# A change to a kernel

A Trainium2 kernel in Tile. Each change is traced through the code before it is run; then its result is given, and at the end why.

## The inputs

From the reference program:

~~~python
kernel_name = 'mk_gnn_resnorm_d1_gnn_r8_99b27d'
_drawn_inputs = setup_inputs
def setup_inputs(seed: int=0):
    np.random.seed(seed)
    _w = jnp.asarray
    def _rec_inputs():
        import jax
        import jax.numpy as jnp
        _gk = jax.random.key(seed)
        x = -0.0003713 + 1 * jax.random.normal(jax.random.fold_in(_gk, 1), (6250, 128), jnp.float32)
        _s = jax.random.randint(jax.random.fold_in(_gk, 2), (100000,), 0, 6250, jnp.int32)
        _d = jax.random.randint(jax.random.fold_in(_gk, 3), (100000,), 0, 6250, jnp.int32)
        _loop = jnp.arange(6250, dtype=jnp.int32)
        src = jnp.concatenate([_s, _d, _loop])
        dst = jnp.concatenate([_d, _s, _loop])
        _o = jnp.argsort(dst, stable=True)
        src = src[_o]
        dst = dst[_o]
        edge_attr_128 = 5.93493e-05 + 1.00006 * jax.random.normal(jax.random.fold_in(_gk, 11), (206250, 128), jnp.float32)
        return (x, src, dst, edge_attr_128)
    x, src, dst, edge_attr_128 = _rec_inputs()
    def _L0_gnn_setup():
        import jax, jax.numpy as jnp
        import numpy as np
        N_NODES = 12500
        N_EDGES = 75000
        HIDDEN = 128
        key = jax.random.key(seed)
        ks = jax.random.split(key, 12)
        s = 0.05
        x = jax.random.normal(ks[0], (N_NODES, HIDDEN), dtype=jnp.float32)
        edge_index = jax.random.randint(ks[1], (2, N_EDGES), 0, N_NODES, dtype=jnp.int64)
        edge_features = jax.random.normal(ks[2], (N_EDGES, HIDDEN), dtype=jnp.float32)
        global_feat = jax.random.normal(ks[3], (1, HIDDEN), dtype=jnp.float32)
        W_c = jax.random.normal(ks[4], (3 * HIDDEN, HIDDEN), dtype=jnp.float32) * s
        b_c = jnp.zeros((HIDDEN,), dtype=jnp.float32)
        W1 = jax.random.normal(ks[5], (HIDDEN, HIDDEN), dtype=jnp.float32) * s
        b1 = jnp.zeros((HIDDEN,), dtype=jnp.float32)
        W2 = jax.random.normal(ks[6], (HIDDEN, HIDDEN), dtype=jnp.float32) * s
        b2 = jnp.zeros((HIDDEN,), dtype=jnp.float32)
        W3 = jax.random.normal(ks[7], (HIDDEN, HIDDEN), dtype=jnp.float32) * s
        b3 = jnp.zeros((HIDDEN,), dtype=jnp.float32)
        return {'x': x, 'edge_index': edge_index, 'edge_features': edge_features, 'global_feat': global_feat, 'W_c': W_c, 'b_c': b_c, 'W1': W1, 'b1': b1, 'W2': W2, 'b2': b2, 'W3': W3, 'b3': b3}
    _L0_gnn_all = _L0_gnn_setup()
    _L0_gnn_in = {k: v for k, v in _L0_gnn_all.items() if k in ('global_feat', 'W_c', 'b_c', 'W1', 'b1', 'W2', 'b2', 'W3', 'b3')}
    del _L0_gnn_all
    return {'x': x, 'src': src, 'dst': dst, 'edge_attr_128': edge_attr_128, 'L0_gnn_global_feat': _L0_gnn_in['global_feat'], 'L0_gnn_W_c': _L0_gnn_in['W_c'], 'L0_gnn_b_c': _L0_gnn_in['b_c'], 'L0_gnn_W1': _L0_gnn_in['W1'], 'L0_gnn_b1': _L0_gnn_in['b1'], 'L0_gnn_W2': _L0_gnn_in['W2'], 'L0_gnn_b2': _L0_gnn_in['b2'], 'L0_gnn_W3': _L0_gnn_in['W3'], 'L0_gnn_b3': _L0_gnn_in['b3']}
def setup_inputs(seed=0):
    import zlib
    import numpy as np
    out = dict(_drawn_inputs(seed))
    spreads = {'L0_gnn_b_c': (0.0, 0.8),
     'L0_gnn_b1': (0.0, 0.8),
     'L0_gnn_b2': (0.0, 0.303),
     'L0_gnn_b3': (0.0, 0.1)}
    factors = {}
    for name, (base, spread) in spreads.items():
        noise = np.random.default_rng([zlib.crc32(name.encode()), seed]).standard_normal(out[name].shape)
        drawn = base * np.exp(spread * noise) if base else spread * noise
        out[name] = jnp.asarray(drawn.astype(out[name].dtype))
    for name, factor in factors.items():
        out[name] = (out[name] * factor).astype(out[name].dtype)
    return out
~~~

## The kernel

This version passes the check below. Parts that the changes do not touch are left out, as marked.

~~~python
from contextlib import ExitStack
import concourse.bass as bass
import concourse.tile as tile
from concourse import mybir
from concourse._compat import with_exitstack
F32 = mybir.dt.float32
BF16 = mybir.dt.bfloat16
I32 = mybir.dt.int32
I16 = mybir.dt.int16
U8 = mybir.dt.uint8
AF = mybir.ActivationFunctionType
ALU = mybir.AluOpType
DVE = mybir.EngineType.DVE
PSUM = bass.MemoryType.PSUM
P = 128
BL = 209
# ... lines 17 to 20 left out
LOAD_COLS = 6
PN = 102
STEP = 16
QUAD = 4
PAIRS = LOAD_COLS // 2
THREE = 3
# ... lines 27 to 29 left out
SOONER = 6
LOAD_CHUNKS = 6
PLACES = 2
FILL = 4
ROW = 136
SETS = 6
FILL_BUCKETS = 5
LATE_BUFS = 8
JOINED = 5
HALF = 4
EACH = 3
COPIES = EACH
EARLY = ()
SCATTER, ADDED = 1.3, 1.87
LOADED, CODED, COMPARED, GATHERED, SETTLED = 34.0, 21.0, 17.5, 14.0, 10.5
NAMED, EQUALLED, SUMMED, READY, NUMBERED = 20.0, 17.5, 14.0, 10.5, 7.5
FIRST = 24.0
LEAD = 0
SHARE = 2
PREP, SUM, FILLED = 0.85, 0.97, 0.6
# ... lines 50 to 55 stand in the diff
BANKS = 3
TABLES = 6
LANES = 12
SYNC = mybir.DependencyInfo(mybir.DependencyClass.Sync, mybir.DependencyReason.DATA)
NO_SYNC = mybir.DependencyInfo(mybir.DependencyClass.NoSync, mybir.DependencyReason.SCHED_ONLY)
@with_exitstack
def kernel_body(
    ctx: ExitStack,
    tc: tile.TileContext,
    x: bass.AP,
    src: bass.AP,
    edge_attr: bass.AP,
    global_feat: bass.AP,
    w_c: bass.AP,
    b_c: bass.AP,
    w1: bass.AP,
    b1: bass.AP,
    w2: bass.AP,
    b2: bass.AP,
    w3: bass.AP,
    b3: bass.AP,
    out: bass.AP,
):
    nc = tc.nc
    N, D = x.shape
    E = edge_attr.shape[0]
    assert D == P and E >= P
    NB = -(-N // BL)
    TB = sum(g[1] for g in GROUPS)
    NC = 2 * TB
    KB = QUAD * (NB + 1)
    assert E >= PN * NC and all(2 * g[1] % QUAD == 0 for g in GROUPS)
    assert NB * STEP <= 500 and KB <= P
    E0 = PN * NC
    T, R = divmod(E - E0, P)
    TC = T + (R > 0)
    W = D + 1
    groups = []
    s0 = c0 = 0
    for n, (size, pairs, chunks, end) in enumerate(GROUPS):
        s1 = s0 + pairs
        c1 = min(TC, c0 + size)
        groups.append((c0, c1, chunks, end, s0, s1))
# ... lines 99 to 101 left out
    rows_of = [((NB - 1) * chunks + end) * P for _, _, chunks, end, _, _ in groups]
    assert all(r <= 1 << 16 for r in rows_of)
    B_MAX = max(g[5] - g[4] for g in groups)
    Q_MAX = 2 * B_MAX // QUAD
    assert Q_MAX <= 128
    const = ctx.enter_context(tc.tile_pool(name="const", bufs=1))
# ... lines 108 to 111 left out
    ones_h = const.tile([P, P], BF16, name="ones_h")
# ... lines 113 to 115 left out
    weight_i = const.tile([P, 1], I32, name="weight_i")
# ... lines 117 to 119 left out
    sums_t = const.tile([P, NB * BL], F32, name="sums_t")
    most_of = const.tile([KB, 3 * G], F32, name="most_of")
    many_i = const.tile([1, 1], I32, name="many_i")
# ... lines 123 to 147 left out
    def rows_dma(out, in_):
        for _ in range(2):
            if put["todo"]:
                put["todo"].pop(0)()
# ... lines 152 to 154 left out
    def node_rows_of(pool, n0, n, bufs=2, load=None):
# ... lines 156 to 163 left out
    rows_p = ctx.enter_context(tc.tile_pool(name="rows", bufs=ROWS))
    sets_p = ctx.enter_context(tc.tile_pool(name="sets", bufs=1))
    with ExitStack() as phase:
        sort_p = phase.enter_context(tc.tile_pool(name="sort", bufs=5))
        pairs_in = phase.enter_context(tc.tile_pool(name="pairs_in", bufs=2))
        per = phase.enter_context(tc.tile_pool(name="per", bufs=2))
        keep = phase.enter_context(tc.tile_pool(name="keep", bufs=1))
        chunks_p = phase.enter_context(tc.tile_pool(name="chunks", bufs=8))
        own_p = phase.enter_context(tc.tile_pool(name="own", bufs=4))
        hots = phase.enter_context(tc.tile_pool(name="hots", bufs=4))
        ps = phase.enter_context(tc.tile_pool(name="ps", bufs=1, space=PSUM))
        both_ps = ps.tile([P, 4 * P], F32, name="both_ps")
        iota_ps, slot_ps, twice_ps = (both_ps[:, a:a + w] for a, w in (
            (0, BL), (2 * P, P), (3 * P, P)))
        def shared():
            nc.gpsimd.iota(iota_f, pattern=[[1, BL + 1]], base=0, channel_multiplier=0,
                           allow_small_or_imprecise_dtypes=True)
            nc.gpsimd.iota(part_f, pattern=[[0, 1]], base=0, channel_multiplier=1,
# ... lines 182 to 184 left out
            v.memset(ones_h, 1.0)
            v.memset(most_of, 0.0)
            v.memset(zero_c, 0.0)
            v.tensor_scalar(weight_i, part_f, 63.0, None, op0=ALU.add)
# ... lines 189 to 194 left out
        src_i = keep.tile([P, TC], I32, name="src_i")
# ... lines 196 to 201 left out
        pair_i = keep.tile([PN, NC], I32, name="pair_i")
        pair_block = keep.tile([PN, NC], BF16, name="pair_block")
        pair_low = pair_i.bitcast(F32)
        by_slot = keep.tile([P, P], F32, name="by_slot")
        rank_h = keep.tile([PN, PN], BF16, name="rank_h")
        unit_h = keep.tile([KB, KB], BF16, name="unit_h")
        lower_h = keep.tile([KB, KB], BF16, name="lower_h")
# ... lines 209 to 212 left out
        quad_of = keep.tile([KB, 2, QUAD], F32, name="quad_of")
        twice = keep.tile([P, P], F32, name="twice")
        half_p = keep.tile([P, 1], F32, name="half_p")
        def code_of(g):
            return float(BL * (G - 1 - g) + 1)
        def scratch(name):
            return per.tile([P, STEP * (NB + 1)], F32, name=name, bufs=1)
# ... lines 220 to 229 left out
        def own_nodes(c0, c1):
            part, node, wrap = whole_nodes(src_i[:, c0:c1], c1 - c0)
            part_i = wrap.bitcast(I32)
            nc.vector.tensor_scalar(part_i, part, 1, None, op0=ALU.add)
            low_i = node.bitcast(I32)
# ... lines 235 to 239 left out
        def node_codes(g):
            _, _, _, _, s0, s1 = groups[g]
            if s1 > s0:
                a, b = 2 * s0, 2 * s1
                part, node, wrap = whole_nodes(pair_i[:, a:b], b - a)
                quot_i = wrap.bitcast(I32)
                block = pair_block[:, a:b]
                over = scratch("third")[:PN, :b - a]
                nc.vector.tensor_scalar(quot_i, part, 1.0 / BL, 0.5 / BL - 0.5, op0=ALU.mult,
                                        op1=ALU.add)
                nc.vector.scalar_tensor_tensor(node, quot_i, -float(BL), part,
                                               op0=ALU.mult, op1=ALU.add)
# ... lines 252 to 254 left out
                nc.vector.scalar_tensor_tensor(node, block, float(BL), node,
                                               op0=ALU.mult, op1=ALU.add)
                nc.vector.tensor_sub(block, quot_i, block)
                nc.vector.tensor_scalar(pair_low[:, a:b], node, code_of(g), None, op0=ALU.add)
# ... lines 259 to 262 left out
        def fill_rows(g):
# ... lines 264 to 272 left out
            def some(b0, b1):
# ... lines 274 to 283 left out
                rows = places[place][b0 * room * P:b1 * room * P, :].rearrange(
                    "(b r) c -> b r c", b=b1 - b0)[:, room * P - tail:, :]
                sync_dma(rows.rearrange("b (p k) c -> p b (k c)", k=k),
                         fill[:, :k * ROW].unsqueeze(1).to_broadcast([P, b1 - b0, k * ROW]))
            def last():
                k = end_tail // P
                r1 = (NB - 1) * room * P + end_room * P
                sync_dma(places[place][r1 - end_tail:r1, :].rearrange("(p k) c -> p (k c)", k=k),
                         fill[:, :k * ROW])
            return [lambda b=b: some(b, min(NB - 1, b + FILL_BUCKETS))
                    for b in range(first, NB - 1, FILL_BUCKETS)] + [last]
        slot_of, pair_of = {}, {}
        slots_done, pairs_done = set(), set()
        def positions(g):
            _, _, room, end_room, s0, s1 = groups[g]
            steps = []
            sets = range(0, 2 * (s1 - s0), STEP)
            quads = 2 * (s1 - s0) // QUAD
            def size(t):
                return min(STEP, 2 * (s1 - s0) - t)
            def per_set(t):
                return size(t) // QUAD
            got = {}
            own = {}
            def opened():
                if sets:
                    slot_of[g] = per.tile([P, 2 * B_MAX], F32, name="slot", bufs=3)
                    pair_of[g] = per.tile([P, B_MAX], I32, name="pair", bufs=3)
                    own["evens"] = per.tile([KB, Q_MAX], BF16, name="evens", bufs=2)
                    own["starts"] = per.tile([KB, Q_MAX], F32, name="starts", bufs=2)
                    own["earlier"] = per.tile([KB, Q_MAX], F32, name="earlier", bufs=1)
            steps.append(opened)
            in_set, small_of = {}, {}
            def whole(t):
# ... lines 318 to 354 stand in the diff
                    part_f[:KB],
# ... lines 356 to 361 stand in the diff
                for q in range(per_set(t)):
                    nc.tensor.matmul(
                        pr[:, q * QUAD * NB:(q + 1) * QUAD * NB], ones_h[:KB, :PN],
                        spread[:, q].rearrange("k (t b) -> k t b", b=NB + 1)[:, :, :NB],
                        start=False, stop=(q == per_set(t) - 1))
            def slot_set(t):
                nc.vector.tensor_reduce(
                    slot_of[g][:PN, t:t + size(t)],
                    small_of.pop(t)[:PN, :size(t) * NB].rearrange("p (t b) -> p t b", b=NB),
                    axis=mybir.AxisListType.X, op=ALU.max)
                slots_done.update((g, t + c) for c in range(size(t)))
            def all_sets():
                small = whole(ps.tile([P, 4, P], F32, name="small", bufs=2))
                small_of["all"] = small
                nc.tensor.matmul(small[:KB, :quads], same_h, own["evens"][:, :quads],
                                 start=True, stop=True)
                nc.tensor.matmul(small[:KB, 128:128 + quads], earlier_h, own["evens"][:, :quads],
                                 start=True, stop=True)
            def all_sets2():
                small = small_of["all"]
                total = per.tile([KB, Q_MAX], F32, name="total", bufs=1)
                base = per.tile([KB, 1], F32, name="base")
                here = own["earlier"][:, :quads]
                nc.vector.tensor_tensor_scan(total[:, :quads], ones[:KB, :quads],
                                             small[:KB, :quads], 0.0, op0=ALU.mult, op1=ALU.add)
                nc.vector.tensor_sub(here, total[:, :quads], small[:KB, :quads])
                nc.vector.tensor_add(here, here, small_of.pop("all")[:KB, 128:128 + quads])
                less = per.tile([KB, 1], F32, name="less")
                full = per.tile([KB, Q_MAX], F32, name="full", bufs=1)[:, :quads]
                nc.vector.tensor_scalar(less, bucket_of[:, 2:3], float((room - end_room) * P), None,
                                        op0=ALU.mult)
                nc.vector.scalar_tensor_tensor(full, here, less, own["evens"][:, :quads],
                                               op0=ALU.add, op1=ALU.add)
                nc.vector.tensor_scalar(full, full, float(room * P) + 0.5, FAR,
                                        op0=ALU.is_gt, op1=ALU.mult)
                nc.vector.scalar_tensor_tensor(
                    base, bucket_of[:, 0:1], float(room * P), bucket_of[:, 1:2],
                    op0=ALU.mult, op1=ALU.add)
                nc.vector.scalar_tensor_tensor(
                    here, here, base, own["starts"][:, :quads], op0=ALU.add, op1=ALU.subtract)
                nc.vector.tensor_max(here, here, full)
                own["total"] = total
            def goals():
                goal = whole(ps.tile([P, 4, P], F32, name="small", bufs=2))
                small_of["goals"] = goal
                nc.tensor.matmul(goal[:KB, 128:128 + quads], minus, own["earlier"][:, :quads],
                                 start=True, stop=True)
            def all_sets3():
                last = own["total"][:, quads - 1:quads]
                much = per.tile([KB, 1], F32, name="much")
                nc.vector.scalar_tensor_tensor(
                    much, bucket_of[:, 2:3], float((room - end_room) * P), last,
                    op0=ALU.mult, op1=ALU.add)
                nc.vector.tensor_scalar(most_of[:, 3 * g:3 * g + 1], much, float(room * P) + 0.5,
                                        None, op0=ALU.is_gt)
                nc.vector.tensor_reduce(much, own["starts"][:, :quads],
# ... lines 418 to 420 left out
                if g < len(TAILS):
                    tail, end_tail = tails_of(g)
                    least, end_least = room * P - tail, end_room * P - end_tail
                    nc.vector.scalar_tensor_tensor(
                        much, bucket_of[:, 2:3], float(least - end_least), last,
                        op0=ALU.mult, op1=ALU.add)
                    nc.vector.tensor_add(much, much, bucket_of[:, 1:2])
                    nc.vector.tensor_scalar(most_of[:, 3 * g + 2:3 * g + 3], much,
                                            float(least) - 0.5, None, op0=ALU.is_lt)
            def goals3():
                by = small_of.pop("goals")[:KB, 128:128 + quads]
                half_i = per.tile([KB, 3, Q_MAX], I32, name="half_i", bufs=1)
                jump = per.tile([KB, Q_MAX, 2, QUAD], BF16, name="jump")
                nc.vector.tensor_scalar(half_i[:, 0, :quads], by, 0.5, None, op0=ALU.mult)
                nc.vector.tensor_scalar(half_i[:, 1, :quads], half_i[:, 0, :quads], 8, None,
                                        op0=ALU.arith_shift_right)
                nc.vector.tensor_scalar(half_i[:, 2, :quads], half_i[:, 0, :quads], 255, None,
                                        op0=ALU.bitwise_and)
                for h in range(2):
                    nc.vector.tensor_tensor(
                        jump[:, :quads, h],
                        quad_of[:, h].unsqueeze(1).to_broadcast([KB, quads, QUAD]),
                        half_i[:, 1 + h, :quads].unsqueeze(2).to_broadcast([KB, quads, QUAD]),
                        op=ALU.mult)
# ... lines 445 to 451 stand in the diff
                    own["starts"][:, q0:q0 + per_set(t)].unsqueeze(2).to_broadcast([KB, per_set(t), P]),
# ... lines 453 to 482 stand in the diff
            at_step(end + 1 + 2 * APART, (0, goals))
# ... lines 484 to 491 stand in the diff
            return steps
        def reduce_steps(g):
            _, _, room, end_room, _, _ = groups[g]
            src_rows = places[place_of[g]]
            loads = []
            for b in range(NB):
                count = room if b < NB - 1 else end_room
                parts = -(-count // LOAD_CHUNKS)
                cuts = [count * k // parts for k in range(parts + 1)]
                loads += [(b, lo, hi, hi == count) for lo, hi in zip(cuts, cuts[1:])]
            halves = []
            for i, (b, lo, hi, last) in enumerate(loads):
                n = -(-(hi - lo) // HALF)
                cuts = [(hi - lo) * k // n for k in range(n + 1)]
                halves += [(i, a, e) for a, e in zip(cuts, cuts[1:])]
            chunks, hots_of, parts_of = {}, {}, {}
            def load(i):
                b, lo, hi, _ = loads[i]
                t = chunks_p.tile([P, LOAD_CHUNKS, ROW], F32, name="chunks")
                chunks[i] = t
# ... lines 512 to 526 left out
            def product(n):
                i, a, e = halves[n]
                b, lo, hi, last = loads[i]
                t, hot = chunks[i], hots_of.pop(n)
                if b % 2 == 0 and lo + a == 0:
                    while len(pending) > SUMS - 1:
                        add()
                    parts_of[b // 2] = ps.tile([P, 2, BL], F32, name="part", bufs=SUMS)
# ... lines 535 to 538 left out
                if e == hi - lo:
                    del chunks[i]
                    if last and (b % 2 == 1 or b == NB - 1):
                        pending.append((b // 2, n))
            def add():
                k, _ = pending.pop(0)
                part = parts_of.pop(k)
                here = sums_t[:, 2 * k * BL:min(NB, 2 * k + 2) * BL]
# ... lines 547 to 559 left out
            for n in range(len(halves)):
                def one(n=n):
# ... lines 562 to 567 left out
                    if pending and n >= pending[0][1] + BEHIND:
                        add()
                steps.append(one)
            def end():
                while pending:
                    add()
            steps.append(end)
            return steps
        def node_rows():
            steps = []
            def flat():
                return ps.tile([P, 4, P], F32, name="small", bufs=2)
            def combine():
                turn = per.tile([P, 2, D], F32, name="turn", bufs=1)
                small = flat()
                nc.tensor.matmul(small[:, 0, :1], wc_sb[:, 2, :], cols[:, 3:4],
                                 start=True, stop=True)
                nc.vector.tensor_add(c_bias, small[:, 0, :1], cols[:, 0:1])
                small = flat()
                for k in range(2):
                    nc.tensor.transpose(small[:, k, :], wc_sb[:, k, :], ident)
                nc.vector.tensor_copy(turn, small[:, :2, :])
                small = flat()
                for k in range(2):
                    nc.tensor.matmul(small[:, k, :], turn[:, k, :], w_sb["w1"],
                                     start=True, stop=True)
                nc.vector.tensor_copy(fold, small[:, :2, :])
            def biases():
                small = flat()
                nc.tensor.matmul(small[:, 0, :1], w_sb["w1"], c_bias, start=True, stop=True)
                nc.vector.tensor_add(z_bias, small[:, 0, :1], cols[:, 1:2])
                nc.vector.tensor_scalar(neg_b2, cols[:, 2:3], -1.0, None, op0=ALU.mult)
                b2_all = per.tile([P, P], F32, name="b2_all", bufs=1)
                nc.vector.tensor_scalar(b2_all, ones, cols[:, 2:3], None, op0=ALU.mult)
                small = flat()
                nc.tensor.matmul(small[:, 0, :], ones[:1, :], b3_row, start=True, stop=False)
                nc.tensor.matmul(small[:, 0, :], b2_all, w_sb["w3"], start=False, stop=True)
                nc.vector.tensor_copy(b3_all, small[:, 0, :])
# ... lines 606 to 609 left out
            def fetch(b0):
                n0, n1 = span(b0)
                of[b0] = node_rows_of(per, n0, n1 - n0)
            def turn(b0):
                turned = flat()
                x_sb = of.pop(b0)
# ... lines 616 to 619 left out
            def turn2(b0):
                n0, n1 = span(b0)
                x_t = per.tile([P, 4 * P], F32, name="x_t", bufs=1)
                nc.vector.tensor_copy(x_t[:, :n1 - n0], of.pop(("turn", b0)).rearrange(
                    "p b n -> p (b n)")[:, :n1 - n0])
                of["x", b0] = x_t
            def first(b0):
                n0, n1 = span(b0)
                z_ps = flat().rearrange("p b n -> p (b n)")
                nc.tensor.matmul(z_ps[:, :n1 - n0], fold[:, 0, :], of.pop(("x", b0))[:, :n1 - n0],
                                 start=True, stop=True)
                of["z", b0] = z_ps
            def first2(b0):
                n0, n1 = span(b0)
                z_sb = per.tile([P, 4 * P], F32, name="z_sb", bufs=1)
                nc.vector.tensor_scalar(z_sb[:, :n1 - n0], of.pop(("z", b0))[:, :n1 - n0], z_bias,
                                        None, op0=ALU.add)
                of["out", b0] = z_sb
            def store(b0):
                n0, n1 = span(b0)
                sync_dma(z_x[:, n0:n1], of.pop(("out", b0))[:, :n1 - n0])
            steps += [combine, lambda: fetch(0), biases]
            for k, b0 in enumerate(blocks_at):
# ... lines 643 to 649 left out
                for step in (turn2, first, first2):
                    steps.append(lambda step=step, b0=b0: step(b0))
# ... lines 652 to 657 left out
        def own_pieces(g, a, b):
            own = [(g, "own", c, min(EACH, min(b, T) - c), P) for c in range(a, min(b, T), EACH)]
            if R and a < b == TC:
                own.append((g, "own", T, 1, R))
            return own
        for g, (a, b, _, _, s0, s1) in enumerate(groups):
            own = own_pieces(g, a, b)
            pairs = [(g, "pair", t, min(PAIRS, s1 - t), P) for t in range(s0, s1, PAIRS)]
            lead = 0 if g else LEAD // EACH
            parts = [(p, j) for p in own[lead:] for j in range(p[3])]
            both = [(p, j) for p in pairs for j in range(p[3])]
            mixed = [(p, j) for p in own[:lead] for j in range(p[3])] + [
# ... lines 670 to 680 left out
        number = {p: i for i, p in enumerate(pieces)}
        for i, piece in enumerate(pieces):
            if piece[1] == "own":
# ... lines 684 to 687 left out
        def load_rows(i):
# ... lines 689 to 691 left out
            if kind == "pair":
                two = rows_p.tile([P, LOAD_COLS, W], F32, name="rows")
                by_part = edge_attr[:E0, :].rearrange("(p t) d -> p t d", p=PN)
                for lo, hi in ((0, 96), (96, PN)):
                    rows_dma(two[lo:hi, :2 * k, :D], by_part[lo:hi, 2 * c:2 * (c + k), :])
                rows_at[i] = two
                return
            rows = own_rows[ring[i] % OWN]
            rows_at[i] = rows
            if r == P:
                rows_dma(
                    rows[:, :k, :D],
                    edge_attr[E0:E0 + P * T, :].rearrange("(p t) d -> p t d",
                                                          p=P)[:, c:c + k, :])
            else:
                rows_dma(rows[:r, 0, :D], edge_attr[E0 + P * T:, :])
        def code_rows(i):
            g, kind, c, k, r = pieces[i]
            if kind == "pair":
                nc.scalar.copy(rows_at[i][:PN, :2 * k, D:W],
# ... lines 712 to 714 left out
        def opened_bank(closes):
            if len(banks) == BANKS:
                banks.pop(0)()
            banks.append(closes)
            return ps.tile([P, THREE, W], F32, name="sorted", bufs=BANKS)
        def name_own(i):
# ... lines 721 to 723 left out
            for j in range(k):
                for n, (node, by) in enumerate(((node_hi, wide_h), (node_lo, ident_h))):
                    nc.tensor.matmul(out[:r, j, :r], node[:r, c + j:c + j + 1].to_broadcast([r, r]),
                                     by[:r, :r], start=(n == 0), stop=(n == 1))
        def equal_own(i):
# ... lines 729 to 733 left out
            nc.vector.tensor_tensor(
                same[:r, :k, :r], named.pop(i)[:r, :k, :r],
                node_f[:r, c:c + k].unsqueeze(2).to_broadcast([r, k, r]), op=ALU.is_equal)
        def sum_own(i):
            _, _, c, k, r = pieces[i]
            same = equal.pop(i)
# ... lines 740 to 744 left out
        def ready_own(i):
# ... lines 746 to 748 left out
            rows_at.pop(i)
            out = summed.pop(i)
            rows = own_p.tile([P, EACH, W], F32, name="own_sum", bufs=6)
            own_of[i] = rows
            nc.scalar.copy(rows[:r, :k, :], out[:r, :k, :])
        def number_own(i):
            _, _, c, k, r = pieces[i]
            rows = own_of[i]
            at = own_p.tile([P, EACH], I32, name="own_at", bufs=6)
            again = own_p.tile([P, EACH], F32, name="own_again", bufs=2)
            nc.vector.tensor_scalar(again[:r, :k], rows[:r, :k, D], most[:r], float(1 << 16),
                                    op0=ALU.is_gt, op1=ALU.mult)
            nc.vector.tensor_add(at[:r, :k], again[:r, :k], node_f[:r, c:c + k])
            own_of[i] = at, rows
        def units(i):
            if i >= len(pieces) or pieces[i][1] != "pair":
# ... lines 765 to 768 left out
        def compare(unit):
# ... lines 770 to 775 left out
            if (2 * i + n) % SHARE == 0:
                at = 2 * (c - groups[g][4] + lo) + n
                nc.vector.tensor_tensor(
                    hot[:PN, :m],
                    slot[:PN, at:at + 2 * m - 1:2].unsqueeze(2).to_broadcast([PN, m, P]),
                    slot_ps[:PN].unsqueeze(1).to_broadcast([PN, m, P]), op=ALU.is_equal)
                return
            for j in range(m):
                at = 2 * (c - groups[g][4] + lo + j) + n
                nc.scalar.activation(hot[:PN, j], by_slot[:PN], AF.Abs,
                                     bias=slot[:PN, at:at + 1], scale=-1.0)
            nc.scalar.activation(hot[:PN, :m], hot[:PN, :m], AF.Relu, bias=ones[:PN, :1],
                                 scale=-1.0)
        def gather(unit):
            i, lo, m, n = unit
            hot = hot_of.pop(unit)
            out = opened_bank(lambda: settle(unit))
            sorted_of[unit] = out
            for j in range(m):
                nc.tensor.matmul(out[:, j, :], hot[:PN, j],
                                 rows_at[i][:PN, 2 * (lo + j) + n, :], start=True, stop=True)
        def settle(unit):
# ... lines 798 to 802 left out
            out = sorted_of.pop(unit)
# ... lines 804 to 806 left out
        limits, issued = {}, {"last": None, "own": False}
        def limit(rows):
            if rows not in limits:
                limits[rows] = nc.gpsimd.alloc_register(f"limit{rows}")
                nc.gpsimd.reg_mov(limits[rows], rows)
            return limits[rows]
        def scatter_row(i, j):
            g, kind, c, k, r = pieces[i]
            if kind == "own":
                at, rows = own_of[i]
                n = c + j
                copy = EARLY[n] if n < len(EARLY) else n % COPIES
                s = nc.gpsimd.indirect_dma_start(
                    out=copy_rows(copy, 0, N + 2),
                    out_offset=bass.IndirectOffsetOnAxis(ap=at[:r, j:j + 1], axis=0),
                    in_=rows[:r, j, :D], in_offset=None, bounds_check=limit(N + 1),
                    oob_is_err=False, compute_op=ALU.add)
# ... lines 824 to 826 left out
                issued["last"], issued["own"] = s.ins, True
                return
            assert (g, c - groups[g][4] + j) in pairs_done
            rows = sets_at[i]
            dst = places[place_of[g]][:rows_of[g], :].rearrange("(n two) c -> n (two c)", two=2)
            at = pair_of[g][:, c - groups[g][4] + j:c - groups[g][4] + j + 1]
            s = nc.gpsimd.indirect_dma_start(
                out=dst, out_offset=bass.IndirectOffsetOnAxis(ap=at, axis=0),
                in_=rows[:, j].rearrange("p a b -> p (a b)"), in_offset=None,
                bounds_check=limit(rows_of[g] // 2 - 1), oob_is_err=False)
            if issued["own"]:
                tc.add_manual_dep(s.ins, issued["last"].name, NO_SYNC,
                                  reason="one order of all scatters")
            issued["last"], issued["own"] = s.ins, False
            tc.declare_no_dep(s.ins, group="scatter",
                              reason="no two edges of a group have one position")
# ... lines 843 to 845 left out
        def tables():
# ... lines 847 to 850 left out
            at = per.tile([KB, 6], F32, name="at_k", bufs=1)
            bucket_at["at"] = at
            for q in range(1, QUAD):
                cmp(at[:, q:q + 1], part, q * (NB + 1) - 0.5, ALU.is_gt)
            v.tensor_add(at[:, 0:1], at[:, 1:2], at[:, 2:3])
            for q in range(3, QUAD):
                v.tensor_add(at[:, 0:1], at[:, 0:1], at[:, q:q + 1])
            cmp(at[:, 4:5], at[:, 0:1], -float(NB + 1), ALU.mult)
            v.tensor_add(at[:, 4:5], at[:, 4:5], part)
            quad, bucket = at[:, 0:1], at[:, 4:5]
# ... lines 861 to 865 left out
            for q in range(QUAD):
                v.memset(q_row[:, q * (NB + 1):(q + 1) * (NB + 1)], float(q))
                v.tensor_copy(b_row[:, q * (NB + 1):(q + 1) * (NB + 1)], iota_f[:, :NB + 1])
# ... lines 869 to 873 left out
            v.tensor_mul(lower_h, q_same, later)
# ... lines 875 to 878 left out
        def more_tables():
# ... lines 880 to 882 left out
            at = bucket_at["at"]
            quad, bucket = at[:, 0:1], at[:, 4:5]
            v.tensor_copy(bucket_of[:, 0:1], bucket)
            cmp(bucket_of[:, 1:2], bucket, NB - 0.5, ALU.is_gt, ALU.mult, FAR)
            cmp(bucket_of[:, 2:3], bucket, NB - 1.0, ALU.is_equal)
            cmp(quad_of[:, 1], iota_f[:KB, :QUAD], quad, ALU.is_equal)
            cmp(quad_of[:, 0], quad_of[:, 1], 256.0, ALU.mult)
            cmp(half_p, part_f, 63.5, ALU.is_gt, ALU.mult, -64.0)
            v.tensor_add(half_p, half_p, part_f)
            cmp(twice[:, :64], iota_f[:, :64], 2.0, ALU.mult)
            v.tensor_copy(twice[:, 64:], twice[:, :64])
            cmp(by_slot[:, :64], twice[:, :64], float(MARK), ALU.add)
            cmp(by_slot[:, 64:], twice[:, 64:], float(MARK + 1), ALU.add)
            v.tensor_copy(slot_ps, by_slot)
            v.tensor_copy(twice_ps, twice)
            cmp(rank_h, iota_f[:PN, :PN], part_f[:PN], ALU.is_equal, ALU.mult, float(MARK))
            before = scratch("first")[:PN, :PN]
            cmp(before, iota_f[:PN, :PN], part_f[:PN], ALU.is_gt)
            v.tensor_add(rank_h, rank_h, before)
        ET = mybir.EngineType
        with tc.manual_schedule(engines={ET.PE, ET.DVE, ET.Activation, ET.SP}):
# ... lines 904 to 907 left out
            sync_dma(pair_i, src[:E0].rearrange("(p t) -> p t", p=PN))
# ... lines 909 to 914 left out
            for rows in own_rows:
                nc.scalar.copy(rows[:, :, D:W], weight.unsqueeze(1).to_broadcast([P, EACH, 1]))
# ... lines 917 to 923 left out
            for p, j in issues:
# ... lines 925 to 928 left out
                now += SCATTER if p[1] == "pair" else ADDED
                ends[i] = now
            early = [i for i, t in enumerate(begins) if t < LOADED]
# ... lines 932 to 944 left out
            def weights():
# ... lines 946 to 948 left out
                for i, v in enumerate((b_c, b1, b2, global_feat.rearrange("o d -> (o d)"))):
# ... lines 950 to 953 left out
            def fetch_zx(k):
                n0, w = node_tiles[k]
                if k < ROWS:
                    t = rows_p.tile([P, LOAD_COLS, W], F32, name="rows")
# ... lines 958 to 965 left out
            def when(t, step):
                events.append((t, len(events), step))
            def over(steps, t0, t1):
                for k, step in enumerate(steps):
# ... lines 970 to 1001 left out
            def count_over():
                small = ps.tile([P, 4, P], F32, name="small", bufs=2)
# ... lines 1004 to 1009 left out
            paired = [i for i in range(len(pieces)) if pieces[i][1] == "pair"]
            for k in range(len(node_tiles)):
                if k < ROWS:
                    at = begins[paired[k - ROWS]] - GATHERED + 8.0
                else:
                    at = begins[paired[k - ROWS - SETS]] + 10.0
# ... lines 1016 to 1046 left out
    ps = ctx.enter_context(tc.tile_pool(name="ps_mlp", bufs=1, space=PSUM))
    many = nc.values_load(many_i[:1, :1], min_val=0, max_val=3 * G * KB)
    def node_layers(merged):
# ... lines 1050 to 1086 left out
        def last_layer(now, n0, w):
            mv, stats, at = now["mv"], now["stats"], now["at"]
# ... lines 1089 to 1106 left out
        def norm(now, last):
            mv, nb = now["mv"], now["at"]
# ... lines 1109 to 1227 left out
    slow = ctx.enter_context(tc.tile_pool(name="slow", bufs=1))
    with tc.If(many > 0):
# ... lines 1230 to 1235 left out
        with tc.For_i(0, E // every, 1) as i:
            rows = slow.tile([P, W], F32, name="slow_rows")
# ... lines 1238 to 1272 left out
            at = slow.tile([P, 1], I32, name="slow_at")
# ... lines 1274 to 1309 left out
~~~

## The check

Each version is built for the chip and then run in the instruction-level simulator with its race detector on. The run must end, and the outputs must be finite and agree with the reference within bounds. A version can fail by a data race, a semaphore race, a deadlock, NaN or inf, wrong values, a read of memory that it has not written, or a refusal by the build. The simulator fills memory that was never written with NaN and refuses most reads of bytes that still belong to an earlier tile. Tile gives a tile its slot at its first write; tiles of one tag take their slots in the order in which the code first writes them, while other ready work may be reordered; a deadlock over slots is found when the kernel is built.

## Change 1, to the kernel above

~~~diff
--- before.py
+++ after.py
@@ -50,6 +50,7 @@
 TOGETHER, BEHIND = 2, 4
 NODES = (2, 6)
 APART = 3
+BATCH = 4
 SUMS = 2
 ROWS = 9
 OWN = 9
@@ -318,37 +319,44 @@
                 return t.rearrange("p a b -> p (a b)")
             def count_set(t):
                 n = size(t)
-                ib = pairs_in.tile([PN, STEP, NB + 1], BF16, name="pair_ib")[:, :n]
+                ib = pairs_in.tile([PN, STEP, NB + 1], BF16, name="pair_ib", bufs=5)[:, :n]
                 in_set[t] = ib
                 cols = slice(2 * s0 + t, 2 * s0 + t + n)
                 nc.vector.tensor_tensor(
                     ib, pair_block[:, cols].unsqueeze(2).to_broadcast([PN, n, NB + 1]),
                     iota_ps[:PN, :NB + 1].unsqueeze(1).to_broadcast([PN, n, NB + 1]),
                     op=ALU.is_equal)
-            def counted(t):
+            def counted(ts):
                 small = whole(ps.tile([P, 4, P], F32, name="small", bufs=2))
-                small_of[t] = small
-                for q in range(per_set(t)):
-                    nc.tensor.matmul(
-                        small[:KB, 500 + q:501 + q],
-                        in_set[t][:, q * QUAD:(q + 1) * QUAD].rearrange("p t b -> p (t b)"),
-                        ones_h[:PN, :1], start=True, stop=True)
-            def even_set(t):
-                q0 = t // QUAD
-                even_i = per.tile([KB, STEP // QUAD], I32, name="even_i")[:, :per_set(t)]
-                nc.vector.tensor_scalar(even_i, small_of[t][:KB, 500:500 + per_set(t)], 1.0, None,
+                small_of["counts", ts] = small
+                for t in ts:
+                    for q in range(per_set(t)):
+                        k = t // QUAD + q - ts[0] // QUAD
+                        nc.tensor.matmul(
+                            small[:KB, k:k + 1],
+                            in_set[t][:, q * QUAD:(q + 1) * QUAD].rearrange("p t b -> p (t b)"),
+                            ones_h[:PN, :1], start=True, stop=True)
+            def quads_of(ts):
+                return slice(ts[0] // QUAD, ts[-1] // QUAD + per_set(ts[-1]))
+            def even_set(ts):
+                at = quads_of(ts)
+                n = at.stop - at.start
+                even_i = per.tile([KB, BATCH * STEP // QUAD], I32, name="even_i")[:, :n]
+                nc.vector.tensor_scalar(even_i, small_of["counts", ts][:KB, :n], 1.0, None,
                                         op0=ALU.add)
                 nc.vector.tensor_scalar(even_i, even_i, 510, None, op0=ALU.bitwise_and)
-                nc.vector.tensor_copy(own["evens"][:, q0:q0 + per_set(t)], even_i)
-            def evened(t):
-                q0 = t // QUAD
-                nc.tensor.matmul(small_of[t][:KB, 506:506 + per_set(t)], lower_h,
-                                 own["evens"][:, q0:q0 + per_set(t)], start=True, stop=True)
+                nc.vector.tensor_copy(own["evens"][:, at], even_i)
+            def evened(ts):
+                at = quads_of(ts)
+                nc.tensor.matmul(small_of["counts", ts][:KB, P:P + at.stop - at.start], lower_h,
+                                 own["evens"][:, at], start=True, stop=True)
+            def started(ts):
+                at = quads_of(ts)
+                nc.vector.tensor_copy(own["starts"][:, at],
+                                      small_of.pop(("counts", ts))[:KB, P:P + at.stop - at.start])
             def rank_set(t):
                 q0 = t // QUAD
-                nc.vector.tensor_copy(own["starts"][:, q0:q0 + per_set(t)],
-                                      small_of[t][:KB, 506:506 + per_set(t)])
-                spread = pairs_in.tile([KB, STEP // QUAD, P], BF16, name="spread")[:, :per_set(t), :KB]
+                spread = pairs_in.tile([KB, STEP // QUAD, P], BF16, name="spread", bufs=3)[:, :per_set(t), :KB]
                 spread_of[t] = spread
                 nc.vector.scalar_tensor_tensor(
                     spread, iota_ps[:KB, :KB].unsqueeze(1).to_broadcast([KB, per_set(t), KB]),
@@ -356,6 +364,7 @@
                     own["starts"][:, q0:q0 + per_set(t)].unsqueeze(2).to_broadcast([KB, per_set(t), KB]),
                     op0=ALU.is_equal, op1=ALU.mult)
             def ranked(t):
+                small_of[t] = whole(ps.tile([P, 4, P], F32, name="small", bufs=2))
                 pr = small_of[t][:PN, :size(t) * NB]
                 spread = spread_of.pop(t)
                 nc.tensor.matmul(pr, rank_h, in_set.pop(t)[:, :, :NB], start=True, stop=False)
@@ -445,7 +454,7 @@
                 got["jump"] = jump
             def pair_set(t):
                 q0 = t // QUAD
-                past = pairs_in.tile([KB, STEP // QUAD, P], BF16, name="spread")[:, :per_set(t)]
+                past = pairs_in.tile([KB, STEP // QUAD, P], BF16, name="spread", bufs=3)[:, :per_set(t)]
                 spread_of["pair", t] = past
                 nc.vector.tensor_tensor(
                     past, twice_ps[:KB].unsqueeze(1).to_broadcast([KB, per_set(t), P]),
@@ -453,30 +462,45 @@
                     op=ALU.is_ge)
             def paired(t):
                 q0, past = t // QUAD, spread_of.pop(("pair", t))
-                small = whole(ps.tile([P, 4, P], F32, name="small", bufs=2))
-                small_of["pair", t] = small
+                ts = batch_of[t]
+                if t == ts[0]:
+                    small_of["pair", ts] = whole(ps.tile([P, 4, P], F32, name="small", bufs=2))
+                small = small_of["pair", ts][:, t - ts[0]:]
                 for q in range(per_set(t)):
                     for h in range(2):
                         nc.tensor.matmul(small[:, q * QUAD:(q + 1) * QUAD], past[:, q],
                                          got["jump"][:, q0 + q, h], start=(h == 0), stop=(h == 1))
-            def pair_set2(t):
-                at = small_of.pop(("pair", t))[:, :size(t)].rearrange("p (b two) -> p b two", two=2)
-                for n in range(2):
-                    rows = slice(64 * n, 64 * n + 64)
-                    nc.vector.tensor_scalar(pair_of[g][rows, t // 2:(t + size(t)) // 2],
-                                            at[rows, :, n], half_p[rows], None, op0=ALU.add)
-                pairs_done.update((g, t // 2 + c) for c in range(size(t) // 2))
+            def pair_set2(ts):
+                t, n = ts[0], ts[-1] + size(ts[-1]) - ts[0]
+                at = small_of.pop(("pair", ts))[:, :n].rearrange("p (b two) -> p b two", two=2)
+                for h in range(2):
+                    rows = slice(64 * h, 64 * h + 64)
+                    nc.vector.tensor_scalar(pair_of[g][rows, t // 2:(t + n) // 2],
+                                            at[rows, :, h], half_p[rows], None, op0=ALU.add)
+                pairs_done.update((g, t // 2 + c) for c in range(n // 2))
             if not sets:
                 return steps
             spread_of = {}
             lanes = {}
             def at_step(k, *todo):
                 lanes.setdefault(k, []).extend(todo)
-            for n, t in enumerate(sets):
-                for k, step in enumerate((count_set, counted, even_set, evened, rank_set, ranked,
-                                          slot_set)):
-                    at_step(8 * n + APART * k, (6 - k, lambda step=step, t=t: step(t)))
-            end = 8 * (len(sets) - 1) + 4 * APART
+            nb = -(-len(sets) // BATCH)
+            batches = [tuple(sets[len(sets) * m // nb:len(sets) * (m + 1) // nb])
+                       for m in range(nb)]
+            batch_of = {t: ts for ts in batches for t in ts}
+            base = 0
+            for ts in batches:
+                n = len(ts)
+                gap = 4 * n - 1
+                for k, t in enumerate(ts):
+                    at_step(base + 4 * k, (6, lambda t=t: count_set(t)))
+                    at_step(base + gap + 9 + 5 * k, (2, lambda t=t: rank_set(t)))
+                    at_step(base + gap + 12 + 5 * k, (1, lambda t=t: ranked(t)))
+                    at_step(base + gap + 15 + 5 * k, (0, lambda t=t: slot_set(t)))
+                for k, step in enumerate((counted, even_set, evened, started)):
+                    at_step(base + gap + APART * k, (-k, lambda step=step, ts=ts: step(ts)))
+                base += 8 * n
+                end = base - 8 * n + gap + 3 * APART
             at_step(end + 1, (-1, all_sets))
             at_step(end + 1 + APART, (0, all_sets2))
             at_step(end + 2 + APART, (1, all_sets3))
@@ -484,8 +508,10 @@
             end += 1 + 3 * APART
             at_step(end, (-1, goals3))
             for n, t in enumerate(sets):
-                for k, step in enumerate((pair_set, paired, pair_set2)):
+                for k, step in enumerate((pair_set, paired)):
                     at_step(end + 4 * n + APART * k, (3 - k, lambda step=step, t=t: step(t)))
+                if t == batch_of[t][-1]:
+                    at_step(end + 4 * n + 2 * APART, (1, lambda t=t: pair_set2(batch_of[t])))
             for k in range(max(lanes) + 1):
                 steps.append(lambda todo=sorted(lanes.get(k, []), key=lambda e: e[0]): [
                     step() for _, step in todo])
~~~

### Trace

1. The hunks, in order.
 - `BATCH = 4` is a new constant.
 - `count_set`: tag "pair_ib" gets `bufs=5`.
 - `counted`, `even_set`, `evened` take a tuple of sets `ts`. Counts go to columns 0.. and prefix sums to columns 128.. of one PSUM "small". "even_i" widens to 16.
 - `started` is new: it fills `own["starts"]` and pops the counts tile.
 - `rank_set` loses its copy; tag "spread" gets `bufs=3`, in `pair_set` too.
 - `ranked` opens its own "small".
 - `paired` and `pair_set2` share one "small" per batch.
 - The lane table is rebuilt.

2. Sizes. N=6250 and BL=209 give NB=30, NB+1=31, KB=124. A full set has 16 columns and 4 quads. "small" is [128, 512] F32, 2 KiB, one bank. The printed PSUM tags are both_ps 1, small 2, part 2, sorted 3: eight banks, with no tag or buffer added.

3. Count columns. For ts=(0,16,32,48), t=16, q=0, `k = t // QUAD + q - ts[0] // QUAD` is 4. For t=48, q=3 it is 15. Columns 0..15 are all written, and `even_set` reads `[:KB, :16]`. For a short last set of 8, `quads_of` ends at t//4+2, and exactly those columns are written. Prefix sums go to 128..143, clear of the counts and inside the bank. Can the later `start=True` damage the counts? The Trainium skill's page on PSUM says such a matmul clears written-bits over the bank's written quadrants and leaves data alone. No count is accumulated, so nothing is lost.

4. PE against VectorE in that bank. `evened` takes `own["evens"]` as its operand, written by the copy after the PSUM read through `even_i`. The data chain orders the read before the PE write, and `started` reads what `evened` wrote. Closed.

5. `starts`. Who writes it before `rank_set`? `started` sits at base+gap+9 with key -3; the first `rank_set` is at base+gap+9 with key 2. The sort puts `started` first. `all_sets2` stands at end+4 = base+gap+13 of the last batch, also later. `evens` is complete at gap+3, and `all_sets` reads it at gap+10.

6. `ranked`. Its new tile is [:102, :480] for a full set. The `rank_h` matmul covers all of that with `start=True`, and the spread matmuls add with `start=False`. The three-step gap to `slot_set` remains, and it pops `small_of[t]`. No other group uses that bank while it is held, so no bit is cleared between the sums.

7. Slots of "pair_ib", n=4, gap=15. Writes are at 0,4,8,12; `ranked` releases at 27,32,37,42. The next batch writes at 32,36,40,44: the first takes the fifth slot, the second needs slot 0 (free at 27), the third slot 1 (32), the fourth slot 2 (37). The batch after starts at 64, past 42. Sizes 3 then 4: writes 24,28,32,36 against releases 23,28,33, where the write at 32 reuses the release at 23 and that at 36 the one at 28. Sizes 2 then 3 hold five tiles in all. No cycle.

8. Slots of "small" between batches. Would three be live? For m sets before and n after, the last old `ranked` is at base+m+6 and its `slot_set` at base+m+9; counts live from base+4n-1 to base+4n+8. With m=4, n=3 that is R 10..13 and C 11..20: two live, and the tile before R (k=2) ended at 8. With m=n=4, R ends at 13 and C opens at 15. The next R opens at base+4n+11, after C ends. Two slots suffice, in strict rotation as well.

9. Slots of "small" at the tail, as offsets from base+gap of a last batch of four. `all_sets` 10..13, R0 12..15, goals 16..19, R1 17..20, R2 22..25, first pair batch 22..37 when it has four sets, R3 27..30, second pair batch from 38. At 22 both R2 and the pair tile open, after goals ended at 19 and R1 at 20. At 27, R3 follows R2's end at 25. At every point two at most are live, and in rotation each newcomer's slot is already released. For any batch, `pair_set2` is at end+4·last+6 and the next batch's first `paired` at end+4·last+7, so the order holds for unequal batches.

10. "spread", three slots. R1 14..17, R2 and P0 19..22, P1 23..26, R3 24..27, P2 27..30. P1 reuses R1's slot, R3 reuses R2's, P2 reuses P0's, each after its release. At 27 the reader in `ranked` (key 1) precedes `pair_set` (key 3). Fine.

11. Pair tile. `small[:, t - ts[0]:]` gives offsets 0,16,32,48, so at most 64 columns. Each quad runs h=0 with start, then h=1, back to back, so a later quad's bit clearing hits only finished sums. `pair_set2` reads n=64 columns as 32 pairs and writes `pair_of` columns t//2..t//2+32, with `half_p[rows]` on the same partitions. The last batch of, say, 16+8 gives n=24, 12 pairs. `jump` comes from `goals3` at key -1, before the first `pair_set` at key 3 in the same step.

12. Names. `base` in `all_sets2` is local to it and does not meet the new integer. `batch_of` is bound before any step runs. The lambdas bind `t` and `ts` by default argument. `end` after the loop uses the last batch's base.

13. Space. "pair_ib" is 992 bytes, so three more buffers are 2976; "spread" is 1024, one more; "even_i" grows by 64 bytes over two buffers. About 4 KiB; the SBUF total cannot be formed with lines left out.

14. Outside windows. `scatter_row` asserts membership in `pairs_done`, which now grows a batch at a time, and `node_rows` shares "small". The `over` windows are left out. In the old lanes two "small" tiles were live for most of counting (8n+3 to 8n+18, spacing 8), so nothing else could have opened there. The new counting phase holds fewer, while the pair phase holds one longer. This remains the open risk.

15. The riskiest new access is the batch-held "small" beside the ranked tiles at the tail. It closes on `at_step(end + 4 * n + 2 * APART, ...)`, which precedes the next batch's `paired`. No fault appears in printed lines; residual risk is a slot deadlock or a failed assertion through hidden windows. The forecast is a pass.

Verdict before the run: it passes the check (chance of passing: 78 in 100).

### Result

The version passed the check. It also gave the right result on a Trainium2 chip.

## Why change 1 passed

A near version read memory that it had not written, or went out of bounds:

~~~text
RuntimeError: Attempt to read data for sbuf tensor starts_262 (id: 76) accessed memory that's uninitialized
~~~

From that version to this one:

~~~diff
--- before.py
+++ after.py
@@ -499,5 +499,5 @@
                     at_step(base + gap + 15 + 5 * k, (0, lambda t=t: slot_set(t)))
                 for k, step in enumerate((counted, even_set, evened, started)):
-                    at_step(base + gap + APART * k, (5 - k, lambda step=step, ts=ts: step(ts)))
+                    at_step(base + gap + APART * k, (-k, lambda step=step, ts=ts: step(ts)))
                 base += 8 * n
                 end = base - 8 * n + gap + 3 * APART
~~~

In `at_step(base + gap + 9 + 5 * k, (2, lambda t=t: rank_set(t)))` the first `rank_set` of a batch falls in lane base+gap+9. `started`, with k=3 and `APART` 3, falls in the same lane. `started` alone now fills `own["starts"]`, because the copy inside `rank_set` was removed.

Within a lane, `sorted(lanes.get(k, []), key=lambda e: e[0])` decides the order, and Python's sort keeps equal keys in the order they were added. The passing `-k` gives `started` key -3 against 2, so the write is traced before the read. The near version's `5 - k` also gave it key 2. The loop over `enumerate(ts)` adds `rank_set` first, so the tie put the read ahead of the write.

The near run reports exactly that: an uninitialized read of "starts_262". Tile tracks dependencies in the order the code traces them, so it cannot make a read wait for a write traced later. This rule comes from the code's lane sort and Tile's tracing order.

PSUM also fits: "small" stays within two live tiles in the printed lanes. `pair_set2` stands one lane before the next batch's first `paired`.

The trace in hindsight. The forecast was right. Step 5 decided it: it put `started` (key -3) and the first `rank_set` (key 2) in lane base+gap+9 and let the sort order them, which is the one thing the near version breaks. Steps 7 to 10 closed slot reuse, and their lane numbers recount correctly. Step 14 rested on left-out `over` windows for `node_rows` and on where `pairs_done` is asserted. The build and run settle both doubts for this input, as they do the SBUF total left open in step 13.

To carry over. When a write is moved out of its reader into a separately scheduled step, compare both lane number and sort key with the first reader's; if they tie, the order of adding decides, and a read traced first gets no dependency on the write.
